# A change to a kernel

A Trainium2 kernel in Tile. Each change is traced through the code before it is run; then its result is given, and at the end why.

## The kernel

This version passes the check below. Parts that the changes do not touch are left out, as marked.

~~~python
from contextlib import ExitStack
import concourse.bass as bass
import concourse.tile as tile
from concourse import mybir
from concourse.bass import ds, ts
from concourse.masks import make_identity
from concourse._compat import with_exitstack
FP = mybir.dt.float32
BF = mybir.dt.bfloat16
I32 = mybir.dt.int32
AF = mybir.ActivationFunctionType
ALU = mybir.AluOpType
AX = mybir.AxisListType
ET = mybir.EngineType
PSUM = bass.MemoryType.PSUM
DRAM = bass.MemoryType.DRAM
P = 128
D = 128
DE = 64
H = 8
EPS = 1e-5
# ... lines 22 to 31 stand in the diff
BIG = float(1 << 20)
MAGIC = float(3 << 22)
NGRP = 5
CHUNKS = (0.213, 0.3, 0.3, 0.187)
BECAUSE = "worked out within these bounds on the chip"
def _ceil(a, b):
    return -(-a // b)
def interleave(*jobs):
    jobs = [[g, max(n, 1), 0] for g, n in jobs]
    while jobs:
        job = min(jobs, key=lambda j: (j[2] + 0.5) / j[1])
        try:
            next(job[0])
# ... lines 45 to 50 stand in the diff
        self.todo = {}
    def after(self, steps, job):
        self.todo.setdefault(self.now + steps, []).append(job)
    def step(self):
        self.now += 1
        for job in self.todo.pop(self.now, []):
            job()
    def rest(self):
        while self.todo:
            self.step()
            yield
@with_exitstack
def kernel_body(ctx: ExitStack, tc: tile.TileContext, n_edges, x, src, dst, ea, w_nv, w_qt, w_kt,
                    w_et, a1, a2, rows, cols, b2, out):
    nc = tc.nc
    NP = x.shape[0]
    NTN = NP // P
    NT = src.shape[1]
    NG = NT // SUPER
    NBIN = DIG * DIG
    assert NTN <= NBIN and NG <= 512 and NP >= WIN
    chunks = []
    g0 = 0
    for i, share in enumerate(CHUNKS):
# ... lines 75 to 84 stand in the diff
    hn_tab = dram.tile([NP, D], FP, name="hn_tab")
# ... lines 86 to 92 stand in the diff
    tabs = [dram.tile([(t + min(n * SUPER, OTHER)) * P, ROW], FP, name=f"tab{c}") for c, (_, n, _, t) in enumerate(chunks)]
    late = ctx.enter_context(tc.tile_pool(name="late", bufs=1))
# ... lines 95 to 101 stand in the diff
            engine.dma_start(out=tabs[c][(b * ct + ct - k) * P:(b + 1) * ct * P, :].rearrange("(p j) r -> p (j r)", p=P),
# ... lines 103 to 110 stand in the diff
    ident = const.tile([P, P], FP, name="ident")
    make_identity(nc, ident)
    ident_b = const.tile([P, P], BF, name="ident_b")
    nc.vector.tensor_copy(ident_b, ident)
    ones = const.tile([P, P], FP, name="ones")
    nc.vector.memset(ones, 1.0)
    ones_b = const.tile([P, P], BF, name="ones_b")
    nc.vector.memset(ones_b, 1.0)
    first = const.tile([P, P], FP, name="first")
    nc.gpsimd.memset(first, 1.0)
    nc.gpsimd.affine_select(out=first, in_=first, compare_op=ALU.is_gt, fill=0.0, base=0,
                            pattern=[[1, P]], channel_multiplier=-1)
    rest_b = const.tile([P, P], BF, name="rest_b")
    nc.vector.tensor_sub(rest_b, ones, first)
    first_b = const.tile([P, P], BF, name="first_b")
    nc.vector.scalar_tensor_tensor(first_b, ident, BIG, first, op0=ALU.mult, op1=ALU.add)
    unbig_b = const.tile([P, P], BF, name="unbig_b")
    nc.vector.tensor_scalar(unbig_b, ident, -BIG, None, op0=ALU.mult)
    def iota(name, n, base, step, mult, kind=FP, p=P, pattern=None):
        i = const.tile([p, n], I32, name=name + "_i")
        nc.gpsimd.iota(i, pattern=pattern or [[step, n]], base=base, channel_multiplier=mult)
        f = const.tile([p, n], kind, name=name)
        nc.vector.tensor_copy(f, i)
        return f
    iota_f = iota("iota_f", P, 1, 1, 0)
    bins_f = iota("bins_f", NBIN, 0, 1, 0)
    bins_b = const.tile([P, NBIN], BF, name="bins_b")
    nc.vector.tensor_copy(bins_b, bins_f)
    edge_f = iota("edge_f", 8 * STR, 0, P, 1)
    part1 = iota("part1", 1, 1, 0, 1)
    third = const.tile([P, 1], FP, name="third")
    nc.vector.tensor_scalar(third, part1, -1.5, 1.0 / 3.0, op0=ALU.add, op1=ALU.mult)
# ... lines 143 to 145 left out
    row_bc = const.tile([P, 5, D], FP, name="row_bc")
    for i in range(5):
        nc.scalar.dma_start(out=row_bc[:, i, :], in_=rows[i:i + 1, :].to_broadcast([P, D]))
    a2_sb = const.tile([P, 32], FP, name="a2_sb")
    nc.vector.memset(a2_sb, 0.0)
    nc.scalar.dma_start(out=a2_sb[:, :H], in_=a2)
    b2_col = const.tile([P, 1], FP, name="b2_col")
    nc.vector.memset(b2_col, 0.0)
    heads = const.tile([P, 4], FP, name="heads")
    nc.vector.memset(heads, 0.0)
    for g in range(4):
        nc.scalar.dma_start(out=b2_col[32 * g:32 * g + H, :], in_=b2.rearrange("a h -> h a"))
        nc.vector.memset(heads[32 * g:32 * g + H, g:g + 1], 1.0)
    w_all = const.tile([P, 4, D], FP, name="w_all")
    bias_all = const.tile([P, 4, D], FP, name="bias_all")
    w_ea = const.tile([P, 2, D], FP, name="w_ea")
    nc.vector.memset(w_ea, 0.0)
    with tc.tile_pool(name="prep", bufs=1) as prep, tc.tile_pool(name="prep_ps", bufs=1, space=PSUM) as pps:
# ... lines 164 to 168 left out
        for i, w in enumerate((w_qt, w_kt, w_et)):
# ... lines 170 to 179 left out
        for i in range(3):
            nc.vector.tensor_copy(colb[:, i, :], col[:, i:i + 1].to_broadcast([P, P]))
# ... lines 182 to 188 left out
    place1 = keep.tile([P, NT], BF, name="place1")
    block = keep.tile([P, NT], BF, name="block")
    base_i = keep.tile([1, NG], I32, name="base_i")
    trips = keep.tile([1, NC + 1], I32, name="trips")
    left = keep.tile([P, NC], FP, name="left")
    t_end = n_edges // P
    live = keep.tile([P, NT - t_end + 1], FP, name="live")
    slots = {}
    with tc.tile_pool(name="index", bufs=1) as ip, tc.tile_pool(name="index_ps", bufs=1, space=PSUM) as ips:
# ... lines 198 to 202 left out
        nc.vector.tensor_scalar(whole, f, 0.5, 1.0 / NTN, op0=ALU.add, op1=ALU.mult)
# ... lines 204 to 206 left out
        nc.vector.scalar_tensor_tensor(f, whole, -float(NTN), f, op0=ALU.mult, op1=ALU.add)
        nc.vector.tensor_scalar(place1, whole, 1.0, None, op0=ALU.add)
        qrow = ip.tile([P, NT], I32, name="qrow")
        nc.vector.scalar_tensor_tensor(qrow, f, float(P), whole, op0=ALU.mult, op1=ALU.add)
# ... lines 211 to 217 left out
        offset = ip.tile([P, NT], FP, name="offset")
# ... lines 219 to 229 left out
        nc.vector.tensor_scalar(inside, offset, 0.0, None, op0=ALU.is_ge)
        nc.vector.scalar_tensor_tensor(inside, offset, float(WIN), inside, op0=ALU.is_lt, op1=ALU.mult)
# ... lines 232 to 237 left out
        for t0 in range(0, NT, 8 * P):
# ... lines 239 to 264 left out
    cp = ctx.enter_context(tc.tile_pool(name="count", bufs=2))
    ip = ctx.enter_context(tc.tile_pool(name="plan", bufs=1))
    ps_c = ctx.enter_context(tc.tile_pool(name="ps_c", bufs=1, space=PSUM))
    ps_t = ctx.enter_context(tc.tile_pool(name="ps_t", bufs=1, space=PSUM))
    t_bank = ps_t.tile([P, 512], FP, name="t_bank")
    start_of = {}
    def count(c):
        g0, n, _, _ = chunks[c]
# ... lines 273 to 275 left out
        for t0 in range(g0 * SUPER, (g0 + n) * SUPER, wide):
# ... lines 277 to 292 left out
            for k in range(m):
                at = (t0 - g0 * SUPER + k) % STR * DIG
# ... lines 295 to 301 left out
    def plan(c):
        ct = chunks[c][2]
# ... lines 304 to 319 left out
    def clear_rest(c):
        ct = chunks[c][2]
        rest = ct - min(SPARE, ct)
        if rest > 0:
            turns = nc.values_load(trips[0:1, c:c + 1], min_val=0, max_val=NTN, skip_runtime_bounds_check_because=BECAUSE)
            with tc.For_i(0, turns, 1) as b:
                for j in range(rest):
                    nc.sync.dma_start(out=tabs[c][ds(b * (ct * P) + j * P, P), :], in_=blank[:, 0:ROW])
    def values(row, engine, high):
        return nc.values_load_multi_w_load_instructions(
            row, engines=[engine], min_val=0, max_val=high, skip_runtime_bounds_check_because=BECAUSE)[1]
    def place_slots(c):
        g0, n, ct, tiles = chunks[c]
        nt = n * SUPER
        slots[c] = late.tile([P, nt], I32, name=f"slots{c % 2}")
        flags = late.tile([P, nt], FP, name="flags")
        run = ps_c.tile([P, 512], FP, name="run")
        nc.tensor.matmul(run[:, :STR * NBIN], lhsT=ones[0:1, :], rhs=start_of[c], start=True, stop=False,
                         skip_group_check=True)
        ones_of = {}
        def select(t0):
            m = min(STR, nt - t0)
            one = cp.tile([P, STR, NBIN], BF, name="one")
            nc.vector.tensor_tensor(
                one[:, :m, :], bins_b.unsqueeze(1).to_broadcast([P, m, NBIN]),
                block[:, g0 * SUPER + t0:g0 * SUPER + t0 + m].unsqueeze(2).to_broadcast([P, m, NBIN]), op=ALU.is_equal)
            ones_of[t0] = one[:, :m, :].rearrange("p m b -> p (m b)")
        def add(t0, matrix):
            o = ones_of[t0]
            nc.tensor.matmul(run[:, :o.shape[1]], lhsT=matrix, rhs=o, start=False, stop=False, skip_group_check=True)
        def settle(t0, t1):
            m = t1 - t0
            num = flags[:, t0:t1]
            blk = block[:, g0 * SUPER + t0:g0 * SUPER + t1]
            rank = cp.tile([P, 8 * STR], FP, name="rank")
            nc.vector.scalar_tensor_tensor(rank[:, :m], blk, -float(ct * P), num, op0=ALU.mult, op1=ALU.add)
            nc.vector.tensor_scalar(rank[:, :m], rank[:, :m], float(ct * P), None, op0=ALU.is_ge)
            nc.vector.scalar_tensor_tensor(rank[:, :m], blk, 0.0, rank[:, :m], op0=ALU.is_lt, op1=ALU.max)
            to = cp.tile([P, 8 * STR], FP, name="to")
            nc.vector.scalar_tensor_tensor(to[:, :m], edge_f[:, :m], float((tiles + t0 % OTHER) * P), num, op0=ALU.add, op1=ALU.subtract)
            nc.vector.tensor_mul(to[:, :m], to[:, :m], rank[:, :m])
            nc.vector.tensor_add(slots[c][:, t0:t1], num, to[:, :m])
            nc.vector.tensor_copy(num, rank[:, :m])
        select(0)
        done = 0
        for t0 in range(0, nt, STR):
            m = min(STR, nt - t0)
# ... lines 367 to 370 left out
            yield
            nc.vector.tensor_reduce(flags[:, t0:t0 + m], run[:, :m * NBIN].rearrange("p (m b) -> p m b", m=m), AX.X, ALU.max)
            if t0 + STR < nt:
                select(t0 + STR)
            nc.vector.tensor_scalar(flags[:, t0:t0 + m], flags[:, t0:t0 + m], -BIG, None, op0=ALU.add)
            if t0 + m - done == 8 * STR or t0 + m == nt:
                settle(done, t0 + m)
                done = t0 + m
            yield
        first_none = max(0, t_end - g0 * SUPER)
        if first_none < nt:
            at = g0 * SUPER + first_none - t_end
            nc.vector.tensor_mul(flags[:, first_none:], flags[:, first_none:], live[:, at:at + nt - first_none])
        nc.vector.tensor_reduce(left[:, c:c + 1], flags, AX.X, ALU.add)
        nc.sync.dma_start(out=flag_d[:, g0 * SUPER:(g0 + n) * SUPER], in_=flags)
        yield
    def ready(c):
        if c > 0:
            yield from clear_ends(c)
        yield from count(c)
        yield from plan(c)
        yield from place_slots(c)
    def ready_steps(c):
        nt = chunks[c][1] * SUPER
        return (_ceil(NTN, 8) + 1 if c > 0 else 0) + _ceil(nt, 5 * STR) + 4 + 2 * _ceil(nt, STR)
    def nodes(np_, tps, mps):
        for t0 in range(0, NTN, NGRP):
            n = min(NGRP, NTN - t0)
# ... lines 399 to 403 left out
            for j0 in range(0, n, 4):
                m = min(4, n - j0)
                tp = tps.tile([P, 4, P], FP, name="tp")
                for j in range(m):
                    nc.tensor.transpose(tp[:, j, :], xt[:, j0 + j, :], ident)
# ... lines 409 to 418 left out
            parts = np_.tile([P, NGRP, 3, D], BF, name="parts")
            parts2 = np_.tile([P, NGRP, 3, 2 * D], BF, name="parts2")
            for s in range(3):
                for to, of in ((parts, qkv[:, :n, 0:D]), (parts2, qkv[:, :n, D:3 * D])):
                    if s < 2:
                        nc.scalar.activation(to[:, :n, s, :], of, AF.Copy)
                        nc.vector.tensor_sub(of, of, to[:, :n, s, :])
                    else:
                        nc.scalar.activation(to[:, :n, s, :], of, AF.Copy)
            nc.scalar.dma_start(out=q_v[:, t0:t0 + n, :], in_=parts[:, :n].rearrange("p t s d -> p t (s d)"))
            nc.scalar.dma_start(out=kv_v[:, t0:t0 + n, :], in_=parts2[:, :n].rearrange("p t s d -> p t (s d)"))
            yield
    with tc.tile_pool(name="nodes", bufs=2) as np_, \
            tc.tile_pool(name="t_ps", bufs=2, space=PSUM) as tps, \
            tc.tile_pool(name="m_ps", bufs=4, space=PSUM) as mps:
# ... lines 434 to 443 stand in the diff
        nc.tensor.transpose(t_bank[0:1, 0:P], top, ident)
        top1 = pool.tile([1, 1], FP, name="top1")
        nc.vector.tensor_reduce(top1, t_bank[0:1, 0:P], AX.X, ALU.max)
        nc.tensor.matmul(t_bank[:, 0:1], lhsT=ones[0:1, :], rhs=top1, start=True, stop=True)
        shift = pool.tile([P, 2], FP, name="shift")
        nc.vector.tensor_copy(shift[:, 1:2], old)
        nc.vector.tensor_max(new, t_bank[:, 0:1], old)
        nc.vector.tensor_scalar(shift[:, 0:1], new, -1.0 / H, None, op0=ALU.mult)
        fade = pool.tile([P, 1], FP, name="fade")
        nc.scalar.activation(fade, shift[:, 1:2], AF.Exp, bias=shift[:, 0:1], scale=1.0 / H)
# ... lines 454 to 469 stand in the diff
        if m > 0:
            t = (g - g0) * SUPER + k
            i = nc.gpsimd.indirect_dma_start(
                out=tabs[c][:, :], out_offset=bass.IndirectOffsetOnAxis(ap=slots[c][:m, t:t + 1], axis=0),
                in_=row[:m, :], in_offset=None)
            for other in sent[-OTHER + 1:]:
                tc.declare_no_dep(i.ins, other, reason="every edge has a slot of its own")
            sent.append(i.ins)
    halves = SUPER // 2
    def first_stage(c):
        g0, n, _, _ = chunks[c]
        sent = []
        ea_v = ea.rearrange("g p f -> p g f")
        win_v = kv_tab.rearrange("n (s d) -> (n s) d", s=3)
        later = Later()
        got = {}
        state = {}
        def load(g):
            i = g - g0
            if i % 2 == 0:
                m = min(2, g0 + n - g)
                state["ea"] = p1.tile([P, 2, halves * P], FP, name="ea_t")
                nc.sync.dma_start(out=state["ea"][:, :m, :], in_=ea_v[:, g:g + m, :])
            if i % 8 == 0:
                state["bases"] = values(base_i[0:1, g:g + min(8, g0 + n - g)], ET.SP, NP - WIN)
            kv = p2.tile([3 * WIN, 2 * D], BF, name="kv")
            nc.sync.dma_start(out=kv, in_=win_v[ds(state["bases"][i % 8] * 3, 3 * WIN), :])
            offs = p2.tile([3 * WIN, SUPER * P], BF, name="offs")
            nc.sync.dma_start(out=offs, in_=off_d[g * SUPER:(g + 1) * SUPER, :].rearrange("t e -> (t e)").unsqueeze(0)
                              .to_broadcast([3 * WIN, SUPER * P]))
            got[g] = state["ea"][:, i % 2, :], kv, offs
        def select(g):
# ... lines 502 to 514 stand in the diff
        select(g0)
        for g in range(g0, g0 + n):
            for k in range(halves):
                later.step()
                ea_g, kv, sel = got[g]
                bank = ps_row.tile([P, 2, 2 * D], FP, name="row_ps")
                nc.tensor.matmul(bank[:, :, 0:D], lhsT=ea_g[:, ts(k, P)], rhs=w_ea, start=True, stop=False,
                                 skip_group_check=True)
                for b in range(2):
                    nc.tensor.matmul(bank[:, b, :], lhsT=sel[:, ts(b * halves + k, P)], rhs=kv, start=False, stop=True,
                                     skip_group_check=True)
                later.after(1, lambda g=g, k=k, bank=bank: evict(g, k, bank))
                if k == 0 and g + 2 < g0 + n:
                    load(g + 2)
                if k == 1 and g + 1 < g0 + n:
# ... lines 530 to 686 stand in the diff
            nc.vector.tensor_reduce(some, left, AX.X, ALU.add)
            nc.tensor.matmul(t_bank[:, 0:1], lhsT=ones, rhs=some, start=True, stop=True)
            nc.vector.tensor_scalar(trips[:, NC:NC + 1], t_bank[0:1, 0:1], 0.0, float(NG), op0=ALU.is_gt, op1=ALU.mult)
            turns = nc.values_load(trips[0:1, NC:NC + 1], min_val=0, max_val=NG, skip_runtime_bounds_check_because=BECAUSE)
            b2_bc = op.tile([P, H], FP, name="b2_bc")
            nc.sync.dma_start(out=b2_bc, in_=b2.to_broadcast([P, H]))
            with tc.For_i(0, turns, 1) as g:
                ea_t = op.tile([P, halves * P], FP, name="ea_t")
                nc.sync.dma_start(out=ea_t, in_=ea.rearrange("g p f -> p g f")[:, ds(g, 1), :].rearrange("p a f -> p (a f)"))
                to = op.tile([P, SUPER], I32, name="to_n")
                nc.sync.dma_start(out=to, in_=dst[:, ds(g * SUPER, SUPER)])
                qrow = op.tile([P, SUPER], I32, name="qrow_n")
                nc.sync.dma_start(out=qrow, in_=qrow_d[:, ds(g * SUPER, SUPER)])
                flag = op.tile([P, SUPER], FP, name="flag")
                nc.sync.dma_start(out=flag, in_=flag_d[:, ds(g * SUPER, SUPER)])
# ... lines 702 to 704 left out
                nc.vector.tensor_scalar(blk, qf, 0.5, 1.0 / P, op0=ALU.add, op1=ALU.mult)
# ... lines 706 to 709 left out
                nc.vector.scalar_tensor_tensor(pl, blk, -float(P), qf, op0=ALU.mult, op1=ALU.add)
                nc.vector.tensor_scalar(pl, pl, 1.0, None, op0=ALU.add)
                z = op.tile([P, SUPER, H], FP, name="z_n")
                v = op.tile([P, SUPER, D], FP, name="v_n")
                for k in range(SUPER):
                    kv = op.tile([P, 6 * D], BF, name="kv_n")
                    nc.gpsimd.indirect_dma_start(out=kv, out_offset=None, in_=kv_tab[:, :],
                                                 in_offset=bass.IndirectOffsetOnAxis(ap=to[:, k:k + 1], axis=0))
                    qr = op.tile([P, 3 * D], BF, name="qr")
                    nc.gpsimd.indirect_dma_start(out=qr, out_offset=None, in_=q_tab.rearrange("t p d -> (t p) d"),
# ... lines 720 to 724 left out
                    hid = whole[:, 0:D]
                    for i in range(3):
                        nc.vector.tensor_add(hid, hid, qr[:, ts(i, D)])
                    b, j = divmod(k, halves)
                    bank = ops_.tile([P, 512], FP, name="bank")
                    nc.tensor.matmul(bank[:, 0:D], lhsT=ea_t[b * DE:(b + 1) * DE, ts(j, P)],
                                     rhs=w_ea[b * DE:(b + 1) * DE, b, :], start=True, stop=True)
                    nc.vector.tensor_add(hid, hid, bank[:, 0:D])
                    low = op.tile([P, D], FP, name="low_n")
                    nc.vector.tensor_scalar(low, hid, SLOPE, None, op0=ALU.mult)
                    nc.vector.tensor_max(hid, hid, low)
                    bank = ops_.tile([P, 512], FP, name="bank")
                    nc.tensor.transpose(bank[:, 0:P], hid, ident)
                    hT = op.tile([P, P], FP, name="hT_n")
                    nc.vector.tensor_copy(hT, bank[:, 0:P])
                    bank = ops_.tile([P, 512], FP, name="bank")
                    nc.tensor.matmul(bank[:, 0:H], lhsT=hT, rhs=a2_sb[:, 0:H], start=True, stop=True)
                    nc.vector.tensor_add(z[:, k, :], bank[:, 0:H], b2_bc)
                nc.vector.scalar_tensor_tensor(z, z, SLOPE, z, op0=ALU.mult, op1=ALU.max)
                sc = op.tile([P, SUPER], FP, name="sc")
                nc.vector.tensor_reduce(sc, z, AX.X, ALU.add)
# ... lines 746 to 756 stand in the diff
                    here = op.tile([P, SUPER], FP, name="here")
                    nc.vector.tensor_tensor(here, blk, bins_f[:, ds(b, 1)].to_broadcast([P, SUPER]), op=ALU.is_equal)
                    bank = ops_.tile([P, 512], FP, name="bank")
                    for k in range(SUPER):
                        w = op.tile([P, P], FP, name="w_n")
                        nc.vector.tensor_scalar(w, iota_f, pl[:, k:k + 1], here[:, k:k + 1], op0=ALU.is_equal, op1=ALU.mult)
# ... lines 763 to 783 stand in the diff
    with tc.tile_pool(name="last", bufs=3) as lp:
        for t0 in range(0, NTN, NGRP):
            n = min(NGRP, NTN - t0)
            xt = lp.tile([P, NGRP, D], FP, name="xt")
            nc.scalar.dma_start(out=xt[:, :n, :], in_=x_v[:, t0:t0 + n, :])
            hn = lp.tile([P, NGRP, D], FP, name="hn")
            nc.sync.dma_start(out=hn[:, :n, :], in_=hn_v[:, t0:t0 + n, :])
            y = acc[:, t0:t0 + n, :]
            nc.vector.scalar_tensor_tensor(y, y, rinv, hn[:, :n, :], op0=ALU.mult, op1=ALU.add)
            normalise(lp, y, n)
            nc.vector.tensor_mul(y, y, row_bc[:, 3, :].unsqueeze(1).to_broadcast([P, n, D]))
            nc.vector.tensor_add(y, y, row_bc[:, 4, :].unsqueeze(1).to_broadcast([P, n, D]))
            nc.vector.tensor_add(y, y, xt[:, :n, :])
            nc.scalar.dma_start(out=out_v[:, t0:t0 + n, :], in_=y)
def kernel(x, src, dst, edge_attr_64, **weights):
    import numpy as np
    import concourse.bacc as bacc
    from concourse.bass_utils import run_bass_kernel_spmd
    w = {k.removeprefix("L0_gnn_"): np.asarray(v) for k, v in weights.items()}
    x, src, dst, ea = (np.asarray(v) for v in (x, src, dst, edge_attr_64))
    n, e = x.shape[0], src.shape[0]
    nodes = _ceil(n, P) * P
    edges = _ceil(e, SUPER * P) * SUPER * P
# ... lines 807 to 832 left out
~~~

## The check

Each version is built for the chip and then run in the instruction-level simulator with its race detector on. The run must end, and the outputs must be finite and agree with the reference within bounds. A version can fail by a data race, a semaphore race, a deadlock, NaN or inf, wrong values, a read of memory that it has not written, or a refusal by the build. The simulator fills memory that was never written with NaN and refuses most reads of bytes that still belong to an earlier tile. Tile gives a tile its slot at its first write; tiles of one tag take their slots in the order in which the code first writes them, while other ready work may be reordered; a deadlock over slots is found when the kernel is built. The race detector takes semaphore waits and drains, with what follows from them, as order. Queue order serves between TensorE's matmuls and transposes, except in the row-tile case below; on another engine it does not order a compute instruction's write after an earlier compute instruction's read, whatever the distance. It also counts as data races, when nothing orders them, two engines on one PSUM bank and 32-partition quadrant, reads included; two matmuls from different row tiles of one tiling mode into one bank and quadrant; and two Pool instructions in which different Q7 cores both read or both write the same 16 partitions, the cores being counted from each operand's start partition. A wait on an engine's compute instruction covers its earlier compute instructions. Most reads of SBUF or PSUM bytes last written under another tensor's name are refused, padding included.

## Change 1, to the kernel above

~~~diff
--- before.py
+++ after.py
@@ -22,10 +22,10 @@
 SLOPE = 0.2
 SUPER = 8
 WIN = 42
-LT = 16
-LV = 8
-SPARE = 3
-OTHER = 920
+QUAD = 4
+LAG = 11
+SPARE = 2
+OTHER = 960
 STR = 5
 DIG = 10
 ROW = 2 * D + 1
@@ -45,6 +45,10 @@
             job[2] += 1
         except StopIteration:
             jobs.remove(job)
+def some_steps(job, n):
+    for _ in range(n):
+        next(job, None)
+        yield
 class Later:
     def __init__(self):
         self.now = 0
@@ -75,10 +79,15 @@
         n = NG - g0 if i == len(CHUNKS) - 1 else max(1, round(NG * share))
         mean = (min((g0 + n) * SUPER * P, n_edges) - g0 * SUPER * P) / NTN
         tiles = _ceil(int(mean + 3.75 * mean ** 0.5) + 1, P)
-        chunks.append((g0, n, tiles, _ceil(NTN * tiles, LT) * LT))
+        chunks.append((g0, n, tiles, NTN * tiles))
         g0 += n
     NC = len(chunks)
-    most_tiles = max(t for _, _, _, t in chunks)
+    most_tiles = max(ct for _, _, ct, _ in chunks)
+    blocks = []
+    for c, (_, _, ct, _) in enumerate(chunks):
+        for b in range(NTN):
+            blocks.append((c, b, ct, _ceil(ct, QUAD), blocks[-1][4] + blocks[-1][3] if blocks else 0))
+        assert 2 * QUAD >= ct > QUAD or 3 * QUAD >= ct > 2 * QUAD
     const = ctx.enter_context(tc.tile_pool(name="const", bufs=1))
     keep = ctx.enter_context(tc.tile_pool(name="keep", bufs=1))
     dram = ctx.enter_context(tc.tile_pool(name="dram", bufs=1, space=DRAM))
@@ -86,7 +95,7 @@
     q_tab = dram.tile([NTN, P, 3 * D], BF, name="q_tab")
     kv_tab = dram.tile([NP, 6 * D], BF, name="kv_tab")
     off_d = dram.tile([NT, P], BF, name="off_d")
-    pl_d = dram.tile([most_tiles, P], BF, name="pl_d")
+    pl_d = dram.tile([4 * most_tiles, P], BF, name="pl_d")
     qrow_d = dram.tile([P, NT], I32, name="qrow_d")
     flag_d = dram.tile([P, NT], FP, name="flag_d")
     hist_d = dram.tile([STR, DIG, DIG], FP, name="hist_d")
@@ -95,7 +104,7 @@
     blank = late.tile([P, SPARE * ROW], FP, name="blank")
     nc.vector.memset(blank, 0.0)
     def clear_ends(c):
-        _, _, ct, nt = chunks[c]
+        ct = chunks[c][2]
         k = min(SPARE, ct)
         engine = nc.gpsimd if c == 0 else nc.sync
         for b in range(NTN):
@@ -103,8 +112,6 @@
                              in_=blank[:, 0:k * ROW])
             if b % 8 == 7:
                 yield
-        for t in range(NTN * ct, nt):
-            engine.dma_start(out=tabs[c][t * P:(t + 1) * P, :], in_=blank[:, 0:ROW])
         yield
     for _ in clear_ends(0):
         pass
@@ -434,10 +441,12 @@
         interleave((ready(0), ready_steps(0)), (nodes(np_, tps, mps), _ceil(NTN, NGRP)))
     acc = late.tile([P, NTN, D], FP, name="acc")
     nc.vector.memset(acc, 0.0)
-    most = late.tile([P, NC + 1], FP, name="most")
-    nc.vector.memset(most[:, 0:1], -1e30)
-    sums = late.tile([P, NC + 1], FP, name="sums")
-    nc.vector.memset(sums[:, 0:1], 0.0)
+    most = late.tile([P, 1], FP, name="most")
+    sums = late.tile([P, 1], FP, name="sums")
+    most_of = late.tile([P, NTN], FP, name="most_of")
+    nc.vector.memset(most_of, -1e30)
+    sums_of = late.tile([P, NTN], FP, name="sums_of")
+    nc.vector.memset(sums_of, 0.0)
     def newest(top_of, old, new, pool):
         top = pool.tile([P, 1], FP, name="top")
         nc.vector.tensor_reduce(top, top_of, AX.X, ALU.max)
@@ -454,16 +463,16 @@
         return fade, shift[:, 0:1]
     main = ctx.enter_context(ExitStack())
     p1 = main.enter_context(tc.tile_pool(name="p1", bufs=2))
-    ph = main.enter_context(tc.tile_pool(name="ph", bufs=3))
-    pq = main.enter_context(tc.tile_pool(name="pq", bufs=4))
-    pv = main.enter_context(tc.tile_pool(name="pv", bufs=3))
+    pb = main.enter_context(tc.tile_pool(name="pb", bufs=5))
+    ps = main.enter_context(tc.tile_pool(name="ps", bufs=5))
     pw = main.enter_context(tc.tile_pool(name="pw", bufs=8))
-    pr = main.enter_context(tc.tile_pool(name="pr", bufs=2))
+    pr = main.enter_context(tc.tile_pool(name="pr", bufs=3))
     p2 = main.enter_context(tc.tile_pool(name="p2", bufs=3))
     p3 = main.enter_context(tc.tile_pool(name="p3", bufs=2))
-    ps_row = main.enter_context(tc.tile_pool(name="ps_row", bufs=3, space=PSUM))
+    ps_row = main.enter_context(tc.tile_pool(name="ps_row", bufs=2, space=PSUM))
     ps_h = main.enter_context(tc.tile_pool(name="ps_h", bufs=2, space=PSUM))
     ps_s = main.enter_context(tc.tile_pool(name="ps_s", bufs=1, space=PSUM))
+    ps_o = main.enter_context(tc.tile_pool(name="ps_o", bufs=1, space=PSUM))
     def scatter(c, g, k, row, sent):
         g0 = chunks[c][0]
         m = min(P, n_edges - (g * SUPER + k) * P)
@@ -502,13 +511,16 @@
             offs = got[g][2]
             nc.vector.tensor_scalar(offs, offs, third[:3 * WIN, :], None, op0=ALU.is_equal)
         def evict(g, k, bank):
-            if k == 0:
-                state["row"] = pr.tile([P, SUPER, ROW], FP, name="row")
-                nc.scalar.activation(state["row"][:, :, 0:1], place1[:, g * SUPER:(g + 1) * SUPER].unsqueeze(2), AF.Copy)
+            at = k % 2
+            if at == 0:
+                state["row"] = pr.tile([P, 2, 2, ROW], FP, name="row")
+                nc.scalar.activation(state["row"][:, :, :, 0:1],
+                                     place1[:, g * SUPER:(g + 1) * SUPER].rearrange("p (b k) -> p b k", b=2)[:, :, k:k + 2]
+                                     .unsqueeze(3), AF.Copy)
             row = state["row"]
-            nc.scalar.activation(row.rearrange("p (b k) r -> p b k r", b=2)[:, :, k, 1:ROW], bank, AF.Copy)
+            nc.scalar.activation(row[:, :, at, 1:ROW], bank, AF.Copy)
             for b in range(2):
-                scatter(c, g, b * halves + k, row[:, b * halves + k, :], sent)
+                scatter(c, g, b * halves + k, row[:, b, at, :], sent)
         load(g0)
         if n > 1:
             load(g0 + 1)
@@ -530,157 +542,169 @@
                     select(g + 1)
                 yield
         yield from later.rest()
-    def second_stage(c):
-        _, _, ct, nt = chunks[c]
-        score = late.tile([P, most_tiles], FP, name="score")[:, :nt]
-        place = late.tile([P, most_tiles], FP, name="place")[:, :nt]
-        tab = tabs[c][0:nt * P, :].rearrange("(i p) r -> p i r", p=P)
-        n_ps = 512 // P
-        NQ = LT // n_ps
-        later = Later()
-        hids, plss, qws = {}, {}, {}
-        state = {}
-        def load(t0):
-            hids[t0] = ph.tile([P, LT, D + 1], FP, name="hid")
-            nc.sync.dma_start(out=hids[t0], in_=tab[:, t0:t0 + LT, 0:D + 1])
-        def load_q(b):
-            qws[b] = pq.tile([P, 3 * D], BF, name="qw")
-            nc.sync.dma_start(out=qws[b], in_=q_tab[b])
-        def places(t0):
-            nc.vector.tensor_copy(place[:, t0:t0 + LT].unsqueeze(2), hids[t0][:, :, 0:1])
-            nc.tensor.transpose(t_bank[:LT, 0:P], place[:, t0:t0 + LT], ident)
-        def put_places(t0):
-            plT = p3.tile([LT, P], BF, name="plT")
-            nc.scalar.activation(plT, t_bank[:LT, 0:P], AF.Copy)
-            nc.sync.dma_start(out=pl_d[t0:t0 + LT, :], in_=plT)
-        def spread_places(t0):
-            plss[t0] = p1.tile([P, LT * P], BF, name="pls")
-            nc.sync.dma_start(out=plss[t0], in_=pl_d[t0:t0 + LT, :].rearrange("t e -> (t e)").unsqueeze(0)
-                              .to_broadcast([P, LT * P]))
-        def select(t0):
-            nc.vector.tensor_scalar(plss[t0], plss[t0], part1, None, op0=ALU.is_equal)
-        def steep(u0, q, h_ps):
-            low = p3.tile([P, n_ps * P], FP, name="low")
+    def second_stage():
+        rows_of, qws, plss, state = {}, {}, {}, {}
+        state["s_ps"] = ps_s.tile([P, 512], FP, name="s_ps")
+        nc.vector.memset(state["s_ps"], 0.0)
+        def load(i):
+            c, b, ct, _, _ = blocks[i]
+            rows_of[i] = pb.tile([P, most_tiles, ROW], FP, name="rows_of")
+            nc.sync.dma_start(out=rows_of[i][:, 0:ct, :],
+                              in_=tabs[c][b * ct * P:(b + 1) * ct * P, :].rearrange("(p j) r -> p j r", p=P))
+            qws[i] = ps.tile([P, 3 * D], BF, name="qw")
+            nc.sync.dma_start(out=qws[i], in_=q_tab[b])
+        def places(i):
+            ct = blocks[i][2]
+            nc.tensor.transpose(t_bank[:ct, 0:P], rows_of[i][:, 0:ct, 0:1].rearrange("p j r -> p (j r)"), ident)
+        def put_places(i):
+            ct = blocks[i][2]
+            plT = p3.tile([most_tiles, P], BF, name="plT")
+            nc.scalar.activation(plT[:ct, :], t_bank[:ct, 0:P], AF.Copy)
+            at = i % 4 * most_tiles
+            nc.sync.dma_start(out=pl_d[at:at + ct, :], in_=plT[:ct, :])
+        def spread_places(i):
+            ct = blocks[i][2]
+            plss[i] = p1.tile([P, most_tiles * P], BF, name="pls")
+            at = i % 4 * most_tiles
+            nc.sync.dma_start(out=plss[i][:, 0:ct * P], in_=pl_d[at:at + ct, :].rearrange("t e -> (t e)").unsqueeze(0)
+                              .to_broadcast([P, ct * P]))
+        def select(i):
+            at = plss[i][:, 0:blocks[i][2] * P]
+            nc.vector.tensor_scalar(at, at, part1, None, op0=ALU.is_equal)
+        def turn(i, q):
+            m = min(QUAD, blocks[i][2] - q * QUAD)
+            h_ps = ps_h.tile([P, QUAD * P], FP, name="h_ps")
+            state[i, q] = h_ps
+            for j in range(m):
+                nc.tensor.matmul(h_ps[:, ts(j, P)], lhsT=rows_of[i][:, q * QUAD + j, 1:D + 1], rhs=ident,
+                                 is_transpose=True, start=j == 0, stop=False, skip_group_check=True)
+            for k in range(3):
+                nc.tensor.matmul(h_ps[:, 0:m * P], lhsT=qws[i][:, ts(k, D)], rhs=plss[i][:, q * QUAD * P:(q * QUAD + m) * P],
+                                 start=False, stop=k == 2, skip_group_check=True)
+        def steep(i, q):
+            m = min(QUAD, blocks[i][2] - q * QUAD)
+            h_ps = state.pop((i, q))[:, 0:m * P]
+            low = p3.tile([P, QUAD * P], FP, name="low")[:, 0:m * P]
             nc.scalar.activation(low, h_ps, AF.Copy, scale=SLOPE)
-            nc.vector.tensor_max(hids[u0][:, q * n_ps:(q + 1) * n_ps, 1:D + 1],
-                                 h_ps.rearrange("p (j e) -> p j e", j=n_ps), low.rearrange("p (j e) -> p j e", j=n_ps))
-        def heads_of(u0):
-            state["s_ps"] = ps_s.tile([P, 512], FP, name="s_ps")
-            for q in range(NQ):
-                nc.tensor.matmul(state["s_ps"][32 * q:32 * (q + 1), :], lhsT=a2_sb,
-                                 rhs=hids[u0][:, q * n_ps:(q + 1) * n_ps, 1:D + 1], start=True, stop=True,
+            nc.vector.tensor_max(rows_of[i][:, q * QUAD:q * QUAD + m, 1:D + 1],
+                                 h_ps.rearrange("p (j e) -> p j e", j=m), low.rearrange("p (j e) -> p j e", j=m))
+        def heads_of(i):
+            _, _, ct, nq, _ = blocks[i]
+            for q in range(nq):
+                m = min(QUAD, ct - q * QUAD)
+                nc.tensor.matmul(state["s_ps"][32 * q:32 * (q + 1), 0:m * P], lhsT=a2_sb,
+                                 rhs=rows_of[i][:, q * QUAD:q * QUAD + m, 1:D + 1], start=True, stop=True,
                                  skip_group_check=True)
-        def add_bias():
+        def add_bias(i):
+            n = 32 * blocks[i][3]
             state["z"] = p3.tile([P, 512], FP, name="z")
-            nc.scalar.activation(state["z"], state["s_ps"], AF.Identity, bias=b2_col)
-        def leaky():
-            z = state["z"]
+            nc.scalar.activation(state["z"][:n, :], state["s_ps"][:n, :], AF.Identity, bias=b2_col[:n, :])
+        def leaky(i):
+            z = state["z"][:32 * blocks[i][3], :]
             nc.vector.scalar_tensor_tensor(z, z, SLOPE, z, op0=ALU.mult, op1=ALU.max)
-        def by_slot():
-            state["by"] = t_bank[:, P:P + LT].rearrange("p (j q) -> p j q", q=NQ)
-            for j in range(n_ps):
-                nc.tensor.matmul(state["by"][:, j, :], lhsT=state["z"][:, ts(j, P)], rhs=heads, start=True, stop=True)
-        def scores(u0):
-            none = p3.tile([P, LT], FP, name="none")
-            nc.vector.tensor_scalar(none, place[:, u0:u0 + LT], 0.0, -1e30, op0=ALU.is_equal, op1=ALU.mult)
-            nc.vector.tensor_add(score[:, u0:u0 + LT].rearrange("p (q j) -> p j q", j=n_ps), state["by"],
-                                 none.rearrange("p (q j) -> p j q", j=n_ps))
-        def block_of(t):
-            return min(t // ct, NTN - 1)
-        for i in range(3):
-            if i * LT < nt:
-                load(i * LT)
-        for b in range(min(3, NTN)):
-            load_q(b)
-        for i in range(2):
-            if i * LT < nt:
-                places(i * LT)
-                put_places(i * LT)
-                spread_places(i * LT)
-        select(0)
-        yield
-        for t0 in range(0, nt, LT):
-            for q in range(NQ):
-                later.step()
-                hid, sel = hids[t0], plss[t0]
-                h_ps = ps_h.tile([P, n_ps * P], FP, name="h_ps")
-                for j in range(n_ps):
-                    nc.tensor.matmul(h_ps[:, ts(j, P)], lhsT=hid[:, q * n_ps + j, 1:D + 1], rhs=ident,
-                                     is_transpose=True, start=j == 0, stop=False, skip_group_check=True)
-                at = t0 + q * n_ps
-                end = at + n_ps
-                while at < end:
-                    b = block_of(at)
-                    to = end if b == NTN - 1 else min(end, (b + 1) * ct)
-                    if at % ct == 0 and at < NTN * ct and b + 3 < NTN:
-                        load_q(b + 3)
-                    for i in range(3):
-                        nc.tensor.matmul(h_ps[:, (n_ps - end + at) * P:(n_ps - end + to) * P], lhsT=qws[b][:, ts(i, D)],
-                                         rhs=sel[:, (at - t0) * P:(to - t0) * P], start=False, stop=i == 2,
-                                         skip_group_check=True)
-                    at = to
-                later.after(1, lambda t0=t0, q=q, h_ps=h_ps: steep(t0, q, h_ps))
-                if q == 2 and t0 + 3 * LT < nt:
-                    load(t0 + 3 * LT)
-                if q == NQ - 1:
-                    later.after(2, lambda t0=t0: heads_of(t0))
-                    later.after(3, add_bias)
-                    later.after(4, leaky)
-                    later.after(5, by_slot)
-                    later.after(6, lambda t0=t0: scores(t0))
-                ahead = t0 + LT
-                if ahead < nt and t0 > 0:
-                    if q == 0:
-                        put_places(ahead)
-                    if q == 1:
-                        spread_places(ahead)
-                if q == 3 and ahead < nt:
-                    select(ahead)
-                ahead = t0 + 2 * LT
-                if q == 3 and ahead < nt:
-                    places(ahead)
-                yield
-        yield from later.rest()
-        fade, shift = newest(score, most[:, c:c + 1], most[:, c + 1:c + 2], p3)
-        nc.scalar.activation(score, score, AF.Exp, bias=shift, scale=1.0 / H)
-        part = p3.tile([P, 1], FP, name="part")
-        nc.vector.tensor_reduce(part, score, AX.X, ALU.add)
-        nc.vector.scalar_tensor_tensor(sums[:, c + 1:c + 2], sums[:, c:c + 1], fade, part, op0=ALU.mult, op1=ALU.add)
-        if c > 0:
-            nc.vector.tensor_scalar(acc, acc, fade, None, op0=ALU.mult)
-        yield
-        later = Later()
-        vs, sums_ps = {}, {}
-        last = NTN * ct
-        def load_v(t0):
-            vs[t0] = pv.tile([P, LV, D], FP, name="v")
-            nc.sync.dma_start(out=vs[t0], in_=tab[:, t0:t0 + LV, D + 1:ROW])
-        def weights(t0, t1):
-            ws = []
-            for t in range(t0, t1):
+        def by_slot(i):
+            nq = blocks[i][3]
+            for j in range(QUAD):
+                nc.tensor.matmul(state["s_ps"][:, 0:nq * QUAD].rearrange("p (q j) -> p j q", j=QUAD)[:, j, :],
+                                 lhsT=state["z"][:32 * nq, ts(j, P)], rhs=heads[:32 * nq, 0:nq], start=True, stop=True,
+                                 skip_group_check=True)
+        def scores(i):
+            _, b, ct, _, _ = blocks[i]
+            none = ps.tile([P, most_tiles], FP, name="none")[:, 0:ct]
+            nc.vector.tensor_scalar(none, rows_of[i][:, 0:ct, 0:1].rearrange("p j r -> p (j r)"), 0.0, -1e30,
+                                    op0=ALU.is_equal, op1=ALU.mult)
+            state["score", i] = score = ps.tile([P, most_tiles + 1], FP, name="score")
+            nc.vector.tensor_copy(score[:, ct:ct + 1], most_of[:, b:b + 1])
+            nc.vector.tensor_add(score[:, 0:ct], state["s_ps"][:, 0:ct], none)
+            state["top"] = ps.tile([P, 1], FP, name="top_of")
+            nc.vector.tensor_reduce(state["top"], score[:, 0:ct], AX.X, ALU.max)
+        def turn_top(i):
+            nc.tensor.transpose(state["s_ps"][0:1, P:2 * P], state["top"], ident)
+        def top_of_all(i):
+            state["top1"] = ps.tile([1, 1], FP, name="top1_of")
+            nc.vector.tensor_reduce(state["top1"], state["s_ps"][0:1, P:2 * P], AX.X, ALU.max)
+        def spread_top(i):
+            nc.tensor.matmul(state["s_ps"][:, 2 * P:2 * P + 1], lhsT=ones[0:1, :], rhs=state["top1"], start=True, stop=True,
+                             skip_group_check=True)
+        def exponentials(i):
+            _, b, ct, _, _ = blocks[i]
+            before = (b - 1) % NTN
+            nc.vector.tensor_max(most_of[:, b:b + 1], state["s_ps"][:, 2 * P:2 * P + 1], most_of[:, before:before + 1])
+            shift = ps.tile([P, 1], FP, name="shift_of")
+            nc.vector.tensor_scalar(shift, most_of[:, b:b + 1], -1.0 / H, None, op0=ALU.mult)
+            score = state["score", i][:, 0:ct + 1]
+            nc.scalar.activation(score, score, AF.Exp, bias=shift, scale=1.0 / H)
+        def add_weights(i):
+            _, b, ct, _, _ = blocks[i]
+            score = state["score", i]
+            part = ps.tile([P, 1], FP, name="part_of")
+            nc.vector.tensor_reduce(part, score[:, 0:ct], AX.X, ALU.add)
+            nc.vector.scalar_tensor_tensor(sums_of[:, b:b + 1], sums_of[:, b:b + 1], score[:, ct:ct + 1], part,
+                                           op0=ALU.mult, op1=ALU.add)
+        def weights(i, q):
+            state["w", i, q] = ws = []
+            for t in range(q * QUAD, min((q + 1) * QUAD, blocks[i][2])):
                 w = pw.tile([P, P], FP, name="w")
-                nc.vector.tensor_scalar(w, iota_f, place[:, t:t + 1], score[:, t:t + 1], op0=ALU.is_equal, op1=ALU.mult)
+                nc.vector.tensor_scalar(w, iota_f, rows_of[i][:, t, 0:1], state["score", i][:, t:t + 1],
+                                        op0=ALU.is_equal, op1=ALU.mult)
                 ws.append(w)
-            later.after(1, lambda: products(t0, ws))
-        def products(t0, ws):
-            for t, w in enumerate(ws, t0):
-                b, j = divmod(t, ct)
-                if j == 0:
-                    sums_ps[b] = ps_h.tile([P, n_ps * P], FP, name="h_ps")
-                nc.tensor.matmul(sums_ps[b][:, 0:D], lhsT=w, rhs=vs[t // LV * LV][:, t % LV, :], start=j == 0,
-                                 stop=j == ct - 1)
-                if j == ct - 1:
-                    later.after(1, lambda b=b: nc.vector.tensor_add(acc[:, b, :], acc[:, b, :], sums_ps[b][:, 0:D]))
-        load_v(0)
-        if LV < last:
-            load_v(LV)
-        for t0 in range(0, last, n_ps):
-            later.step()
-            weights(t0, min(t0 + n_ps, last))
-            if t0 % LV == LV - n_ps and t0 + n_ps + LV < last:
-                load_v(t0 + n_ps + LV)
+        def products(i, q):
+            ct = blocks[i][2]
+            if q == 0:
+                state["o_ps"] = ps_o.tile([P, 512], FP, name="o_ps")
+            for t, w in enumerate(state.pop(("w", i, q)), q * QUAD):
+                nc.tensor.matmul(state["o_ps"][:, 0:D], lhsT=w, rhs=rows_of[i][:, t, D + 1:ROW], start=t == 0,
+                                 stop=t == ct - 1)
+        def add_sums(i):
+            _, b, ct, _, _ = blocks[i]
+            nc.vector.scalar_tensor_tensor(acc[:, b, :], acc[:, b, :], state.pop(("score", i))[:, ct:ct + 1],
+                                           state["o_ps"][:, 0:D], op0=ALU.mult, op1=ALU.add)
+        plan_of = {}
+        def at(when, turn_, job, *args):
+            plan_of.setdefault(when, []).append((turn_, len(plan_of[when]) if when in plan_of else 0, job, args))
+        for i, (c, b, ct, nq, i0) in enumerate(blocks):
+            t = 2 * i0
+            at(t - lead(nq), 2, load, i)
+            at(t - 4, 3, places, i)
+            at(t - 3, 0, put_places, i)
+            at(t - 2, 0, spread_places, i)
+            at(t - 1, 3, select, i)
+            for q in range(nq):
+                at(t + 2 * q, 1, turn, i, q)
+                at(t + 2 * q + 1, 0, steep, i, q)
+            t += 2 * nq
+            at(t - 1, 3, heads_of, i)
+            at(t, 0, add_bias, i)
+            at(t, 3, leaky, i)
+            at(t + 1, 0, by_slot, i)
+            at(t + 1, 3, scores, i)
+            at(t + 2, 0, turn_top, i)
+            at(t + 2, 3, top_of_all, i)
+            at(t + 3, 0, spread_top, i)
+            at(t + 3, 2, exponentials, i)
+            at(t + 4, 3, add_weights, i)
+            t = 2 * i0 + LAG
+            for q in range(nq):
+                at(t + 2 * q - 1, 0, weights, i, q)
+                at(t + 2 * q, 1, products, i, q)
+            at(t + 2 * nq - 1, 0, add_sums, i)
+        for when in range(min(plan_of), max(plan_of) + 1):
+            for _, _, job, args in sorted(plan_of.get(when, []), key=lambda j: j[:2]):
+                job(*args)
             yield
-        yield from later.rest()
+    def lead(nq):
+        return 9 if nq > 2 else 7
+    def second_stage_from(c):
+        _, _, _, nq, i0 = blocks[c * NTN]
+        return 2 * i0 - lead(nq)
+    def all_sums():
+        nc.vector.tensor_copy(most, most_of[:, NTN - 1:NTN])
+        shift = const.tile([P, 1], FP, name="shift_all")
+        nc.vector.tensor_scalar(shift, most, -1.0 / H, None, op0=ALU.mult)
+        nc.scalar.activation(most_of, most_of, AF.Exp, bias=shift, scale=1.0 / H)
+        nc.vector.tensor_mul(sums_of, sums_of, most_of)
+        nc.vector.tensor_reduce(sums, sums_of, AX.X, ALU.add)
+        nc.vector.tensor_mul(acc, acc, most_of.unsqueeze(2).to_broadcast([P, NTN, D]))
     def other_edges():
         with tc.tile_pool(name="others", bufs=1) as op, tc.tile_pool(name="others_ps", bufs=1, space=PSUM) as ops_:
             some = op.tile([P, 1], FP, name="some")
@@ -746,11 +770,11 @@
                 none = op.tile([P, SUPER], FP, name="none_n")
                 nc.vector.tensor_scalar(none, flag, 1e30, -1e30, op0=ALU.mult, op1=ALU.add)
                 nc.vector.tensor_add(sc, sc, none)
-                fade, shift = newest(sc, most[:, NC:NC + 1], most[:, NC:NC + 1], op)
+                fade, shift = newest(sc, most, most, op)
                 nc.scalar.activation(sc, sc, AF.Exp, bias=shift, scale=1.0 / H)
                 part = op.tile([P, 1], FP, name="part_n")
                 nc.vector.tensor_reduce(part, sc, AX.X, ALU.add)
-                nc.vector.scalar_tensor_tensor(sums[:, NC:NC + 1], sums[:, NC:NC + 1], fade, part, op0=ALU.mult, op1=ALU.add)
+                nc.vector.scalar_tensor_tensor(sums, sums, fade, part, op0=ALU.mult, op1=ALU.add)
                 nc.vector.tensor_scalar(acc, acc, fade, None, op0=ALU.mult)
                 nc.vector.tensor_mul(v, v, sc.unsqueeze(2).to_broadcast([P, SUPER, D]))
                 with tc.For_i(0, NTN, 1) as b:
@@ -763,21 +787,27 @@
                         nc.tensor.matmul(bank[:, 0:D], lhsT=w, rhs=v[:, k, :], start=k == 0, stop=k == SUPER - 1)
                     a = acc[:, ds(b, 1), :].rearrange("p a d -> p (a d)")
                     nc.vector.tensor_add(a, a, bank[:, 0:D])
+    second = second_stage()
+    ends = [second_stage_from(c) for c in range(NC)]
+    ends.append(2 * (blocks[-1][4] + blocks[-1][3]) + LAG)
     for c in range(NC + 1):
         jobs = []
         if c < NC:
             clear_rest(c)
             jobs.append((first_stage(c), chunks[c][1] * halves))
         if c > 0:
-            jobs.append((second_stage(c - 1), chunks[c - 1][3] // 2 + 20))
+            n = ends[c] - ends[c - 1]
+            jobs.append((some_steps(second, n), n))
         if c + 1 < NC:
             jobs.append((ready(c + 1), ready_steps(c + 1)))
         with tc.manual_schedule(engines={ET.PE, ET.DVE, ET.Activation, ET.SP}):
             interleave(*jobs)
+    assert next(second, None) is None
     main.close()
+    all_sums()
     other_edges()
     total_ps = t_bank[:, 0:P]
-    nc.tensor.matmul(total_ps[:, 0:1], lhsT=ones, rhs=sums[:, NC:NC + 1], start=True, stop=True)
+    nc.tensor.matmul(total_ps[:, 0:1], lhsT=ones, rhs=sums, start=True, stop=True)
     rinv = const.tile([P, 1], FP, name="rinv")
     nc.vector.reciprocal(rinv, total_ps[:, 0:1])
     out_v = out.rearrange("(p t) d -> p t d", p=P)
~~~

### Trace

1. Hunks in order.
- Constants: LT and LV go; QUAD=4, LAG=11, SPARE=2, OTHER=960 come in.
- `some_steps` is new.
- `chunks[3]` becomes `NTN * tiles`; a `blocks` list `(c, b, ct, nq, i0)` and an assert on ct are added.
- `pl_d` gets `4 * most_tiles` rows; `clear_ends` loses its tail loop.
- `most`/`sums` become [P,1]; `most_of`/`sums_of` are [P,NTN].
- Pools: ph, pq and pv go; pb (5) and ps (5) come; pr 3; ps_row 2; ps_o 1.
- `evict` uses row tiles [P,2,2,ROW].
- `second_stage` becomes one planned generator running across chunks, with tags rows_of, qw, pls, plT, low, z, score, w and banks h_ps, s_ps, o_ps.
- `all_sums` is new, and the driver loop is changed.

2. PSUM banks: ps_c 1, ps_t 1, ps_row 2, ps_h 2, ps_s 1, ps_o 1, which is 8 if ps_c holds one tag. The Trainium skill gives eight 2 KiB banks per partition. Before, 1+1+3+2+1 was also 8. The SBUF total cannot be formed from the printed lines.

3. `evict`: k=0 and k=2 allocate a row tile. The place1 view `(b k)` cut at `k:k+2` has shape [P,2,2], matching `row[:, :, :, 0:1]`. k=1 and k=3 fill `at`=1. Each `scatter` takes `row[:, b, at, :]` after column 0 and its own 256 columns are written. No unwritten byte is read.

4. Does s_ps expose unwritten or harmful columns? `nc.vector.memset(state["s_ps"], 0.0)` covers the bank. For a short last quad, `heads_of` leaves columns beyond m*P stale but finite. `by_slot` multiplies by `heads`, so another group's stale values are scaled by 0, and `score[:, 0:ct]` drops absent slots. Its output column is q*4+j, which is the slot number. All matmuls into this bank start at row 0, so no two row tiles meet.

5. s_ps reuse between blocks: `exponentials(i)` reads column 2P at 2*i0+2nq+3, turn 2. `heads_of(i+1)` with nq=2 comes at 2*i0+2nq+3, turn 3, after it. With nq=3 it comes later still. Values stay right.

6. Running maximum: block 0 reads `most_of` column NTN-1, which is -1e30. Later blocks read column b-1, and the first block of a new chunk reads the last column of the chunk before. `all_sums` rescales every column to the last maximum. `score[:, ct]` fades both `sums_of` and `acc`. The arithmetic agrees.

7. Step count: the plan starts at -lead(nq of block 0) = ends[0]. The last `add_sums` is at 2*i0+LAG+2nq-1 = ends[-1]-1. All steps are run.

8. Small slots. pls (2): spread at t-2, last use t+2(nq-1); the spread of block i+2 is at t+6 or later. score (5) lives about 10 steps. w (8): four are written one step before their products. o_ps: `add_sums` at t+LAG+2nq-1 precedes the next block's first product. These fit.

9. rows_of has 5 slots. Load is at 2*i0-lead, turn 2; the last reader is `products(i, nq-1)` at 2*i0+11+2(nq-1), turn 1. For nq=2 throughout: last use 2*i0+13 turn 1, load(i+5) at 2*i0+20-7=+13 turn 2. It fits by one turn. For nq=3 throughout: last use +15, load(i+5) at +21.

10. What if nq goes from 2 to 3 between chunks? Five nq=2 blocks advance 20 steps, but `return 9 if nq > 2 else 7` puts the load at +11 turn 2, while the last product is at +13 turn 1. The load then asks for a slot two steps before its release is issued.

11. Does that change of nq occur? n_edges/NTN is not printed. The window is 42 nodes per 1024 edges, so a degree well below 25 would put most edges outside it. At degree 32, n_edges/NTN is about 4096. Chunk 0 then has mean 872+111+1, so ct=8 and nq=2. Chunk 1 has 1229+131+1, so ct=11 and nq=3. All-nq=2 needs a degree under about 24. nq=3 already in chunk 0 needs above about 33. A mixture is strongly indicated, and `lead` itself distinguishes the two.

12. Run it with NTN=79 as an example: chunk 1 starts at block 79, i0=158, so load(79) is at 316-9=307 = ends[1]. That is the first step of `second` in the phase c=2. Held slots are blocks 74 to 78. Block 74 has i0=148; its products are at 307 and 309. So load(79) on `nc.sync` waits for the PE work of step 309.

13. Can PE reach step 309? In phase 2 `interleave` has second with n=781-307=474, first_stage with about 94*4=376, and ready with about 220. The keys 0.5/474, 0.5/376 and 0.5/220 come first, then 1.5/474. So the order is second(307), first_stage(first step), ready, second(308), and so on.

14. The first step of first_stage issues `nc.sync.dma_start(out=kv, ...)`, ea and offs on SP, behind the blocked load(79). Then `select(g0)` on DVE needs offs, and the PE matmuls `lhsT=ea_g...` and `rhs=kv` need those DMAs. The order is pinned by `tc.manual_schedule(engines={ET.PE, ET.DVE, ET.Activation, ET.SP})`. The weights of step 308 stand behind `select` on DVE, and the products of step 309 stand behind the first_stage matmuls on PE.

15. The cycle: SP load(79) waits for products(74,1). Those stand on PE behind a first_stage matmul, which waits for kv and offs issued on SP after load(79). `tc.manual_schedule` lists SP, so SP cannot pass. No printed line gives a sixth slot.

16. The other transition, 3 to 2, gives load(i+5) at 30-7=+23 against last use +15, which closes. load(80) at 313 turn 2 against block 75's product at 313 turn 1 also closes.

17. Ranking: only the rows_of slot cycle at the chunk 0 to chunk 1 boundary survives. It is certain on this pinned order if the first chunk has nq=2 and the second nq=3, which rests on an inferred edge count. The forecast is a deadlock over slots, found at build. SBUF space is a weaker, unsummed risk.

Verdict before the run: it deadlocks (chance of passing: 27 in 100).

### Result

The version deadlocked.

~~~text
DeadlockException: Deadlock detected!
Tile rows_of_29960 (needed by I-29961, InstDMACopy from kernel.py::552) is waiting for a slot of tag 'rows_of' (without tag= or offset=, a tile's tag is its name) of pool 'pb' (bufs=5); all of that tag's slots are held by rows_of_29164, rows_of_29333, rows_of_29499, rows_of_29681, rows_of_29850.
If the tiles on a line above must be live at the same time, raise bufs= for their tag or give some of them another tag.
  line 859, in kernel: with tile.TileContext(nc) as tc:
~~~

## Trying a fix

Steps 12 and 15 found this cycle. The message's `rows_of_29960`, loaded in `second_stage`, lacks one of five `pb` slots. Likely it is step 12's case, the first block of chunk 1, requested two steps before the last product of the block five before it. `lead` must return 7, so the request follows that product; a sixth slot costs SBUF.

~~~diff
--- before.py
+++ after.py
@@ -694,5 +694,5 @@
             yield
     def lead(nq):
-        return 9 if nq > 2 else 7
+        return 7
     def second_stage_from(c):
         _, _, _, nq, i0 = blocks[c * NTN]
~~~

With `nq` 2 before 3, the load moves from +11 to +13 turn 2, behind the product at +13 turn 1; mixed and all-three windows leave more room. `places` stays three steps later, and `second_stage_from` moves by the same amount. No slot or byte is added. The early build deadlock may have hidden a race, an untested PSUM ordering or wrong values in the rewritten stage, and the printed lines do not settle all of those. Chance of passing: 77 in 100.

The patched version passed the check.

The patched version passes, so the check no longer finds the slot deadlock; it was not run on a chip. The patch cures the fault for the check. It gives up the lead of 9 for every block with `nq` 3, though `lead` "must return 7" overstates: only the first such block after blocks with `nq` 2 asks too early. "`places` stays three steps later" is false there: its distance from the load falls from five steps to three. "Mixed and all-three windows leave more room" is too wide: where a block with `nq` 3 is followed by four with `nq` 2, the fifth block's load comes at 22-7=+15 turn 2 and the first block's last product at +15 turn 1, which is again a room of one turn.

## Why change 1 failed

A sixth `rows_of` tile gets a slot only after the last reader of an old one. `at(t - lead(nq), 2, load, i)` looks only at the new block's `nq`, while that reader's step depends on the blocks before it.

A load queued a few steps before that reader need not deadlock. Before the change, `load(t0 + 3 * LT)` at `q == 2` asked for the slot of `hids[t0]` three steps before `heads_of(t0)`. Likely that wait was harmless because `first_stage` had by then loaded its groups ahead. At a phase start nothing of the new `first_stage` is loaded, but each `second_stage(c)` began with its slots free, since the stage before had been run to its end. The generator that now runs across chunks carries held slots into the new phase, so the early load can stand ahead of all of the new phase's `first_stage` DMAs.

With a lead of 7 the phase boundary moves with the load, to the step of the product. Both then stand in the first step that the generator runs in the new phase, and there the product, at turn 1, is queued before the load, at turn 2.

On a chip. The build stops while the instructions are being ordered, so no program exists and nothing reaches a chip.

The trace in hindsight. The forecast was right. Step 10 decided it: 20-9=+11 for the load against 11+2=+13 for the last product; steps 12 to 15 carried it to a cycle. Step 11 rested on a guess, since the edge count is not printed, and step 12 on an assumed `NTN` of 79; the two-step gap needs neither value, only the change from 2 to 3. The result settles that a `rows_of` load does meet five held slots. The SP, DVE and PE cycle of steps 14 and 15 stays likely, as the message names only the slots. The SBUF space left unsummed in step 2 is settled for the build by the patched version, which keeps five buffers.

To carry over. In a hand-planned software pipeline whose prefetch lead depends on the block's size, compare each load's step with the last read of the tile `bufs` blocks earlier, above all where the size changes, and check which later work on the loading engine that last read depends on.
